# A change to a kernel

A Trainium2 kernel in raw Bass. Each change is traced through the code before it is run; then its result is given, and at the end why.

## The inputs

From the reference program:

~~~python
kernel_name = 'mk_dlrm_tower_d1_rec_r8_01dc1e'
~~~

The reference program's inputs, by name, type and shape:

~~~text
dense_ctx: float32 [1024, 16]
ids: int32 [1024, 32]
tbl_0: float32 [125000, 16]
tbl_1: float32 [1250, 16]
tbl_2: float32 [1000, 16]
tbl_3: float32 [125000, 16]
tbl_4: float32 [125000, 16]
tbl_5: float32 [1250, 16]
tbl_6: float32 [12500, 16]
tbl_7: float32 [1250, 16]
tbl_8: float32 [1000, 16]
tbl_9: float32 [1000, 16]
tbl_10: float32 [1250, 16]
tbl_11: float32 [125000, 16]
tbl_12: float32 [1250, 16]
tbl_13: float32 [12500, 16]
tbl_14: float32 [1250, 16]
tbl_15: float32 [1250, 16]
tbl_16: float32 [1000, 16]
tbl_17: float32 [1000, 16]
tbl_18: float32 [12500, 16]
tbl_19: float32 [125000, 16]
tbl_20: float32 [125000, 16]
tbl_21: float32 [1250, 16]
tbl_22: float32 [125000, 16]
tbl_23: float32 [125000, 16]
tbl_24: float32 [12500, 16]
tbl_25: float32 [125000, 16]
tbl_26: float32 [125000, 16]
tbl_27: float32 [125000, 16]
tbl_28: float32 [12500, 16]
tbl_29: float32 [125000, 16]
tbl_30: float32 [12500, 16]
tbl_31: float32 [1000, 16]
W_top1: float32 [272, 512]
b_top1: float32 [512]
W_top2: float32 [512, 256]
b_top2: float32 [256]
W_top3: float32 [256, 1]
L0_rec_W0: float32 [128, 1024]
L0_rec_b0: float32 [128]
L0_rec_W1: float32 [128, 2048]
L0_rec_b1: float32 [128]
L0_rec_W2: float32 [128, 2048]
L0_rec_b2: float32 [128]
~~~

## The kernel

This version passes the check below. Parts that the changes do not touch are left out, as marked.

~~~python
from contextlib import ExitStack
import concourse.bass as bass
from concourse import mybir
ALU = mybir.AluOpType
ACT = mybir.ActivationFunctionType
F32 = mybir.dt.float32
F32R = mybir.dt.float32r
I32 = mybir.dt.int32
U32 = mybir.dt.uint32
P = 128
FIELDS = 32
EMBED = 16
HALF = 64
QUAD = 4
COLS = QUAD * P
TILES_PER_BLOCK = EMBED // QUAD
ITEM = 2
GROUP = 4
CHUNKS = FIELDS * HALF // P
GROUPS = CHUNKS // GROUP
ITEMS = CHUNKS // ITEM
XROWS = FIELDS + FIELDS // 2
DENSE = 16
TOP1, TOP2 = 512, 256
def number(t):
    return TILES_PER_BLOCK * t[0] + t[1]
def after(t, n):
    return (t[0], t[1] + n)
def uses_of_parity(t):
    return TILES_PER_BLOCK // 2 * t[0] + t[1] // 2 + 1
TAIL = (0, -1)
SLOT = [(1, 0), (1, 1), (2, 0), (1, 2), (2, 1), (1, 3), TAIL, (0, 0), (2, 2), (1, 4), (0, 1),
        (2, 3), (1, 5), (2, 4), (1, 6), (2, 5), (1, 7), (2, 6), (2, 7)]
START = 2
WHOLE, BY_POOL, BY_DVE = range(3)
SPLIT = (BY_POOL, BY_DVE)
RING = (4, 4, 2)
RAW_RING = (None, 2, 1)
LOOKUPS_AFTER = (0, 1, 2, 1, 1, 2, 1)
def kind_of(item):
    if item[0] == 1:
        return WHOLE
    return BY_DVE if item[0] == 0 or item == (2, 6) else BY_POOL
def slot_items(n, tiles):
    tile = {0: n + 1, 1: n, 2: n - 1}
    return [x for x in SLOT if 0 <= tile[x[0]] < tiles]
def of_kind(items, kind):
    return [x for x in items if x != TAIL and kind_of(x) == kind]
class Plan:
    def __init__(self, tiles):
        self.tiles = tiles
        self.steady = [len(of_kind(SLOT, kind)) for kind in (WHOLE, *SPLIT)]
        assert all(TILES_PER_BLOCK * n % ring == 0 for n, ring in zip(self.steady, RING))
        assert all(TILES_PER_BLOCK * self.steady[kind] % RAW_RING[kind] == 0 for kind in SPLIT)
    def items(self, s):
        return slot_items(number(s), self.tiles) if isinstance(s[0], int) else SLOT
    def before(self, kind, n):
        return sum(len(of_kind(slot_items(m, self.tiles), kind)) for m in range(-1, n))
    def entry(self, s, item):
        kind = kind_of(item)
        rank = of_kind(self.items(s), kind).index(item)
        if isinstance(s[0], int):
            return self.before(kind, number(s)) + rank
        return TILES_PER_BLOCK * self.steady[kind] * s[0] + self.before(kind, s[1]) + rank
    def place(self, s, item, ring):
        kind = kind_of(item)
        if isinstance(s[0], int):
            return self.entry(s, item) % ring[kind]
        return (self.before(kind, s[1]) + of_kind(SLOT, kind).index(item)) % ring[kind]
def dlrm_tower(nc, dense_ctx, ids, tables, w_top1, b_top1, w_top2, b_top2, w_top3,
               w0, b0, w1, b1, w2, b2, xcols, out):
    batch = ids.shape[0]
    BLOCKS = batch // P
    TILES = BLOCKS * TILES_PER_BLOCK
    assert len(tables) == FIELDS
    plan = Plan(TILES)
    LAST0, LAST1, LAST2 = (0, GROUP // ITEM - 1), (1, ITEMS - 1), (2, ITEMS - 1)
    with ExitStack() as ctx:
        def sb(name, shape, dt=F32):
            return ctx.enter_context(nc.sbuf_tensor(name, shape, dt))
        def ps(name, shape):
            return ctx.enter_context(nc.psum_tensor(name, shape, F32))
        def sem(name):
            return ctx.enter_context(nc.semaphore(name))
        w0T_high = sb("w0T_high", [P, GROUP, P], F32R)
        w0T_low = sb("w0T_low", [P, GROUP, P], F32R)
        w0T_tail = sb("w0T_tail", [FIELDS, P])
        w1T = sb("w1T", [P, CHUNKS, P])
        w2T_high = sb("w2T_high", [P, CHUNKS, P], F32R)
        w2T_low = sb("w2T_low", [P, CHUNKS, P], F32R)
        wt3 = sb("wt3", [P, TOP2 // P])
        ident = sb("ident", [P, P])
        bias0 = sb("bias0", [P, 1])
# ... lines 94 to 103 left out
        four_times = sb("four_times", [P, QUAD, GROUP, FIELDS])
        xrows = sb("xrows", [XROWS, COLS])
        shifted = sb("shifted", [P, GROUP, COLS])
        shifted_tail = sb("shifted_tail", [FIELDS, COLS])
        spread = [sb(f"spread{p}", [P, CHUNKS, COLS]) for p in range(2)]
        prod = [sb(f"prod{r}", [P, ITEM, COLS]) for r in range(RING[WHOLE])]
        prod_tail = sb("prod_tail", [FIELDS, COLS])
        unsplit = [None] + [[sb(f"unsplit{kind}{r}", [P, ITEM, COLS]) for r in range(RAW_RING[kind])]
                            for kind in SPLIT]
        high = [None] + [[sb(f"high{kind}{r}", [P, ITEM, COLS], F32R) for r in range(RING[kind])]
# ... lines 114 to 120 left out
        y0 = ps("y0", [P, COLS])
        y1 = ps("y1", [P, COLS])
        y2 = [ps(f"y2_{p}", [P, COLS]) for p in range(2)]
        h0 = [ps(f"h0_{p}", [P, COLS]) for p in range(2)]
        h1 = ps("h1", [P, COLS])
        xT = ps("xT", [P, COLS])
        prep = [bank[:, :].rearrange("p (a b) -> p a b", b=P) for bank in y2]
# ... lines 128 to 133 left out
        s_top_w = sem("s_top_w")
        s_top_b = sem("s_top_b")
        s_ones = sem("s_ones")
        s_ident = sem("s_ident")
        s_neg = sem("s_neg")
        s_sym = sem("s_sym")
        s_turned = sem("s_turned")
        s_stored = sem("s_stored")
        s_w_high = sem("s_w_high")
        s_denseT = sem("s_denseT")
        s_now = sem("s_now")
        s_block = sem("s_block")
        s_looked = sem("s_looked")
        s_emb = sem("s_emb")
        s_four = sem("s_four")
        s_xT = sem("s_xT")
        s_xrows = sem("s_xrows")
        s_xcols = sem("s_xcols")
        s_shifted = sem("s_shifted")
        s_spread = [[sem(f"s_spread{p}{g}") for g in range(GROUPS)] for p in range(2)]
        s_made = [sem(f"s_made{kind}") for kind in (WHOLE, *SPLIT)]
        s_high = [None] + [sem(f"s_high{kind}") for kind in SPLIT]
        s_low = [None] + [sem(f"s_low{kind}") for kind in SPLIT]
        s_used = [sem(f"s_used{kind}") for kind in (WHOLE, *SPLIT)]
        s_tail = sem("s_tail")
        s_tail_used = sem("s_tail_used")
        s_h0 = sem("s_h0")
        s_h1 = sem("s_h1")
        s_sum0 = sem("s_sum0")
        s_sum1 = sem("s_sum1")
        s_sum2 = sem("s_sum2")
        s_fold = sem("s_fold")
        s_z = sem("s_z")
# ... lines 167 to 175 left out
        w0_dist = flat(spread[0][:, 14:16, :])
# ... lines 177 to 184 left out
        PREP_GROUPS = 2 + 2 * GROUPS
        block = ctx.enter_context(nc.Block())
        @block.sync
        def _(sp):
            sp.dma_start(ids_sb[:, :, :], ids.rearrange("(n p) f -> p n f", p=P)).then_inc(s_ids, 16)
            sp.dma_start(w0_raw, w0[:, :]).then_inc(s_w0, 16)
            sp.dma_start(w1_raw[0:HALF, :], w1[HALF:P, :]).then_inc(s_w1, 16)
            sp.dma_start(w1_raw[HALF:P, :], w1[0:HALF, :]).then_inc(s_w1, 16)
            sp.dma_start(w2_raw, w2[:, :]).then_inc(s_w2, 16)
            for to, of in ((bias0[HALF:P, :], b0[HALF:P]), (bias1[0:HALF, :], b1[HALF:P]),
                           (bias_all[0:HALF, 0:1], b0[0:HALF]), (bias_all[HALF:P, 0:1], b1[0:HALF]),
                           (bias_all[:, 1:2], b2)):
                sp.dma_start(to, of.rearrange("(p a) -> p a", a=1)).then_inc(s_biases, 16)
            def load_factors(t):
                sp.wait_ge(s_xrows, number(t) + 1)
                sp.dma_start(xcols[number(t)], xrows[:, :]).then_inc(s_xcols, 16)
                sp.wait_ge(s_xcols, 16 * (number(t) + 1))
                x = xcols[number(t)]
                for j in range(GROUP):
                    sp.dma_start(shifted[FIELDS * j:FIELDS * (j + 1), :, :],
                                 bass.AP(x.tensor, x.offset + j * COLS,
                                         [[COLS, FIELDS], [GROUP * COLS, GROUP], [1, COLS]])
                                 ).then_inc(s_shifted, 16)
                sp.dma_start(shifted_tail[:, :], x[FIELDS // 2:XROWS, :]).then_inc(s_shifted, 16)
                k = t[1]
                for g in range(GROUPS):
                    if not (isinstance(t[0], int) and number(t) < 2):
                        item = (2, GROUP // ITEM * (g + 1) - 1)
                        sp.wait_ge(s_made[kind_of(item)], plan.entry(after(t, -1), item) + 1)
                    for half in range(2):
                        sp.dma_start(spread[k % 2][HALF * half:HALF * (half + 1), GROUP * g:GROUP * (g + 1), :],
                                     bass.AP(x.tensor, x.offset + (2 * GROUP * g + half) * COLS,
                                             [[0, HALF], [2 * COLS, GROUP], [1, COLS]])
                                     ).then_inc(s_spread[k % 2][g], 16)
            sp.dma_start(wt3[:, :], w_top3.rearrange("(c p) n -> p (c n)", p=P), allow_slow_non_contiguous=True).then_inc(s_top_b, 16)
            sp.dma_start(bt1[:, :], b_top1.rearrange("(c p) -> p c", p=P), allow_slow_non_contiguous=True).then_inc(s_top_b, 16)
            sp.dma_start(bt2[:, :], b_top2.rearrange("(c p) -> p c", p=P), allow_slow_non_contiguous=True).then_inc(s_top_b, 16)
            sp.wait_ge(s_stored, PREP_GROUPS)
            load_factors((0, 0))
            load_factors((0, 1))
            load_factors((0, 2))
            with sp.Fori(0, BLOCKS - 1) as i:
                for k in range(START, START + TILES_PER_BLOCK):
                    load_factors((i, k + 1))
            load_factors((BLOCKS - 1, START + 1))
            sp.wait_ge(s_made[kind_of(LAST2)], plan.entry((BLOCKS - 1, TILES_PER_BLOCK - 1), LAST2) + 1)
            sp.dma_start(dense_raw.rearrange("p (n c) -> p n c", c=DENSE),
                         dense_ctx.rearrange("(n p) c -> p n c", p=P)).then_inc(s_dense, 16)
            sp.dma_start(wt1, w_top1[0:2 * P, :].rearrange("(c p) n -> p c n", p=P)).then_inc(s_top_w, 16)
            sp.dma_start(wt1_dense, w_top1[2 * P:2 * P + DENSE, :]).then_inc(s_top_w, 16)
            sp.dma_start(wt2, w_top2.rearrange("(c p) n -> p c n", p=P)).then_inc(s_top_w, 16)
            for n in range(2):
                sp.wait_ge(s_row, n + 1)
                sp.dma_start(out.rearrange("b a -> a b")[:, TOP1 * n:TOP1 * (n + 1)],
                             y_rows[n][0:1, :]).then_inc(s_out, 16)
            sp.wait_ge(s_out, 32)
        @block.gpsimd
        def _(pool):
            pool.memset(ident[:, :], 0.0).then_inc(s_ones, 1)
            pool.wait_ge(s_ones, 1)
            pool.affine_select(out=ident[:, :], in_=ident[:, :], compare_op=ALU.not_equal, fill=1.0,
                               base=0, pattern=[[-1, P]], channel_multiplier=1).then_inc(s_ident, 1)
            pool.wait_ge(s_ids, 16)
            def next_ids(b):
                pool.tensor_copy(ids_now[:, :], ids_sb[:, bass.ds(b, 1), :]).then_inc(s_now, 1)
                pool.wait_ge(s_now, b + 1)
                pool.sem_inc(s_block, 1)
            def begin(b):
                pool.wait_ge(s_looked, 16 * FIELDS * b)
                pool.wait_ge(s_emb, b)
                next_ids(b)
            def look_up(f):
                pool.indirect_dma_start(
                    out=looked_up[:, f, :], out_offset=None, in_=tables[f][:, :],
                    in_offset=bass.IndirectOffsetOnAxis(ap=ids_now[:, f:f + 1].bitcast(U32), axis=0),
                ).then_inc(s_looked, 16)
            def split_low(s, item):
                e, kind = plan.entry(s, item), BY_POOL
                pool.wait_ge(s_high[kind], e + 1)
                r = plan.place(s, item, RING)
                pool.tensor_tensor(low[kind][r][:, :, :], unsplit[kind][plan.place(s, item, RAW_RING)][:, :, :],
                                   high[kind][r][:, :, :].bitcast(F32), ALU.subtract).then_inc(s_low[kind], 1)
            def slot(s):
                quarter = (s[1] + 2) % TILES_PER_BLOCK
                b = s[0] + (s[1] + 2) // TILES_PER_BLOCK + 1
                left = list(range(FIELDS // TILES_PER_BLOCK)) if not isinstance(b, int) or b < BLOCKS else []
                mine = of_kind(plan.items(s), BY_POOL)
                for n, item in enumerate(mine):
                    split_low(s, item)
                    if n == 1 and left and quarter == 0:
                        begin(b)
                    if n >= 1:
                        for _ in range(LOOKUPS_AFTER[n]):
                            if left:
                                look_up(FIELDS // TILES_PER_BLOCK * quarter + left.pop(0))
                for f in left:
                    look_up(FIELDS // TILES_PER_BLOCK * quarter + f)
            next_ids(0)
            for f in range(FIELDS):
                look_up(f)
            begin(1)
            for f in range(FIELDS // TILES_PER_BLOCK):
                look_up(f)
            for k in range(-1, START):
                slot((0, k))
            with pool.Fori(0, BLOCKS - 2) as i:
                for k in range(START, START + TILES_PER_BLOCK):
                    slot((i, k))
            for k in range(START, 2 * TILES_PER_BLOCK + 1):
                slot((BLOCKS - 2, k))
        @block.tensor
        def _(pe):
            def turn(n, chunks, rows, source):
                if n >= 2:
                    pe.wait_ge(s_stored, n - 1)
                for c in range(chunks):
                    last = pe.transpose(prep[n % 2][0:rows, c, :], source(c), ident[:, :])
                last.then_inc(s_turned, 1)
            pe.wait_ge(s_ident, 1)
            pe.wait_ge(s_sym, 6)
            turn(0, GROUP, P, lambda c: w0_dist[:, P * c:P * (c + 1)])
            turn(1, 1, FIELDS, lambda c: w0_dist[:, P * GROUP:P * GROUP + FIELDS])
            pe.wait_ge(s_w1, 32)
            for g in range(GROUPS):
                turn(2 + g, GROUP, P, lambda c: w1_raw[:, P * (GROUP * g + c):P * (GROUP * g + c + 1)])
            pe.wait_ge(s_w2, 16)
            for g in range(GROUPS):
                turn(2 + GROUPS + g, GROUP, P, lambda c: w2_raw[:, P * (GROUP * g + c):P * (GROUP * g + c + 1)])
            pe.wait_ge(s_stored, PREP_GROUPS)
            def turn_x(t):
                pe.wait_ge(s_four, number(t) + 1)
                if not (isinstance(t[0], int) and number(t) == 0):
                    pe.wait_ge(s_xrows, number(t))
                    pe.wait_ge(s_made[kind_of(LAST0)], plan.entry(after(t, -2), LAST0) + 1)
                for e in range(QUAD):
                    last = pe.transpose(xT[:, P * e:P * (e + 1)],
                                        four_times[:, e, :, :].rearrange("p a f -> p (a f)"), ident[:, :])
                last.then_inc(s_xT, 1)
            def accumulator(s, layer):
                return y2[(s[1] - 1) % 2] if layer == 2 else (y0, y1)[layer]
            def begin_layer(s, layer):
                if layer == 0:
                    pe.wait_ge(s_h0, number(s) + 1)
                    pe.wait_ge(s_sum0, number(s) + 1)
                elif layer == 1:
                    pe.wait_ge(s_h1, number(s))
                    pe.wait_ge(s_sum1, number(s))
                elif not isinstance(s[0], int) or number(s) >= 2:
                    pe.wait_ge(s_sum2, number(s) - 2)
            def multiply(s, item):
                layer, n = item
                y = accumulator(s, layer)
                if item == TAIL:
                    begin_layer(s, 0)
                    pe.wait_ge(s_tail, number(s) + 2)
                    pe.matmul(y[:, :], w0T_tail[:, :], prod_tail[:, :], start=True, stop=False).then_inc(s_tail_used, 1)
                    return
                if n == 0 and layer > 0:
                    begin_layer(s, layer)
                e, kind = plan.entry(s, item), kind_of(item)
                if kind == WHOLE:
                    z = prod[plan.place(s, item, RING)]
                    pe.wait_ge(s_made[kind], e + 1)
                    for c in range(ITEM):
                        last = pe.matmul(y[:, :], w1T[:, ITEM * n + c, :], z[:, c, :], start=(n == 0 and c == 0),
                                         stop=(item == LAST1 and c == ITEM - 1))
                    last.then_inc(s_used[kind], 1)
                else:
                    z = high[kind][plan.place(s, item, RING)]
                    pe.wait_ge(s_high[kind], e + 1)
                    for c in range(ITEM):
                        for w in ((w0T_high, w0T_low) if layer == 0 else (w2T_high, w2T_low)):
                            pe.matmul(y[:, :], w[:, ITEM * n + c, :], z[:, c, :],
                                      start=(layer == 2 and n == 0 and c == 0 and w is w2T_high), stop=False)
            def multiply_low(s, item):
                layer, n = item
                kind = kind_of(item)
                z = low[kind][plan.place(s, item, RING)]
                pe.wait_ge(s_low[kind], plan.entry(s, item) + 1)
                for c in range(ITEM):
                    last = pe.matmul(accumulator(s, layer)[:, :], (w0T_high if layer == 0 else w2T_high)[:, ITEM * n + c, :],
                                     z[:, c, :], start=False, stop=(item in (LAST0, LAST2) and c == ITEM - 1))
                last.then_inc(s_used[kind], 1)
            def slot(s):
                items = plan.items(s)
                nxt = after(s, 2)
                turn_after = (2, 4) if (2, 4) in items else items[-1]
                waiting = None
                for item in items:
                    multiply(s, item)
                    if waiting:
                        multiply_low(s, waiting)
                    waiting = item if item != TAIL and kind_of(item) != WHOLE else None
                    if item == turn_after and (not isinstance(s[0], int) or number(nxt) < TILES):
                        if waiting and item == items[-1]:
                            multiply_low(s, waiting)
                            waiting = None
                        turn_x(nxt)
                if waiting:
                    multiply_low(s, waiting)
            turn_x((0, 0))
            for k in range(-1, START):
# ... lines 387 to 395 left out
            for b in range(BLOCKS):
                last = pe.transpose((y0, xT)[b // GROUP][0:DENSE, P * (b % GROUP):P * (b % GROUP + 1)],
                                    dense_raw[:, DENSE * b:DENSE * (b + 1)], ident[:, :])
            last.then_inc(s_denseT, 1)
            pe.wait_ge(s_denseT, 2)
            pe.wait_ge(s_z, 2 * BLOCKS)
            pe.wait_ge(s_top_w, 3 * 16)
            pe.wait_ge(s_top_b, 3 * 16)
            step = 0
# ... lines 405 to 416 left out
            for n in range(2):
                pe.wait_ge(s_relu, TOP1 // P * (n + 1))
                for m in range(TOP2 // P):
                    pe.wait_ge(s_relu, step - len(banks) + 1)
                    bank = banks[step % len(banks)]
                    for c in range(TOP1 // P):
                        last = pe.matmul(bank[:, :], wt2[:, c, P * m:P * (m + 1)],
                                         hidden1[:, TOP1 // P * n + c, :], start=(c == 0), stop=(c == TOP1 // P - 1))
                    last.then_inc(s_top, 1)
                    step += 1
            for n in range(2):
                pe.wait_ge(s_relu, 2 * TOP1 // P + TOP2 // P * (n + 1))
                for c in range(TOP2 // P):
                    last = pe.matmul(y2[n][0:1, :], wt3[:, c:c + 1],
                                     hidden2[:, TOP2 // P * n + c, :], start=(c == 0), stop=(c == TOP2 // P - 1))
                last.then_inc(s_top, 1)
        @block.scalar
        def _(act):
            act.wait_ge(s_biases, 5 * 16)
            def take_rows(t):
                b = t[0] + t[1] // TILES_PER_BLOCK
                act.wait_ge(s_looked, 16 * FIELDS * (b + 1))
                act.copy(emb[:, :, :], looked_up[:, :, :]).then_inc(s_emb, 1)
            def repeat_fields(t):
                q = t[1] % TILES_PER_BLOCK
                act.wait_ge(s_emb, t[0] + t[1] // TILES_PER_BLOCK + 1)
                act.wait_ge(s_xT, number(t))
                act.copy(four_times[:, :, :, :],
                         emb[:, :, QUAD * q:QUAD * (q + 1)].rearrange("p f e -> p e f").unsqueeze(2).to_broadcast(
                             [P, QUAD, GROUP, FIELDS])).then_inc(s_four, 1)
            def take_x(t):
                act.wait_ge(s_xT, number(t) + 1)
                act.wait_ge(s_xcols, 16 * number(t))
                act.copy(xrows[:, :], xT[0:XROWS, :]).then_inc(s_xrows, 1)
            def go_on(h, y, half, bias, s_h):
                lanes = slice(half * HALF, half * HALF + HALF)
                for to in (slice(0, HALF), slice(HALF, P)):
                    last = act.activation(h[to, :], y[lanes, :], ACT.Relu, bias=bias[lanes, :])
                last.then_inc(s_h, 1)
            def split_high(s, item):
                e, kind = plan.entry(s, item), kind_of(item)
                act.wait_ge(s_made[kind], e + 1)
                if not isinstance(e, int) or e >= RING[kind]:
                    act.wait_ge(s_used[kind], e - RING[kind] + 1)
                act.copy(high[kind][plan.place(s, item, RING)][:, :, :],
                         unsplit[kind][plan.place(s, item, RAW_RING)][:, :, :]).then_inc(s_high[kind], 1)
            def slot(s):
                items = plan.items(s)
                nxt = after(s, 2)
                more = not isinstance(s[0], int) or number(nxt) < TILES
                ready_after = (2, 0) if (2, 0) in items else None
                if more and not ready_after:
                    if nxt[1] % TILES_PER_BLOCK == 0:
                        take_rows(nxt)
                    repeat_fields(nxt)
                for item in items:
                    if item != TAIL and kind_of(item) != WHOLE:
                        split_high(s, item)
                    if more and item == ready_after:
                        if nxt[1] % TILES_PER_BLOCK == 0:
                            take_rows(nxt)
                        repeat_fields(nxt)
                if LAST0 in items:
                    act.wait_ge(s_used[kind_of(LAST0)], plan.entry(s, LAST0) + 1)
                    go_on(h0[(s[1] + 1) % 2], y0, 1, bias0, s_h0)
                if more:
                    take_x(nxt)
                if LAST1 in items:
                    act.wait_ge(s_used[WHOLE], plan.entry(s, LAST1) + 1)
                    if LAST2 in items:
                        act.wait_ge(s_made[kind_of(LAST2)], plan.entry(s, LAST2) + 1)
                    go_on(h1, y1, 0, bias1, s_h1)
            take_rows((0, 0))
# ... lines 490 to 522 left out
        def _(dve):
# ... lines 524 to 526 left out
            for n in range(2):
                dve.tensor_tensor(wide[:, :, FIELDS * n:FIELDS * (n + 1)], raw, raw.rearrange("p f g -> p g f"),
                                  ALU.add).then_inc(s_sym, 1)
            dve.wait_ge(s_sym, 2)
            def diagonal(ap, width, start, count):
                return bass.AP(ap.tensor, ap.offset + start, [list(ap.ap[0]), [width + 1, count]])
            H = FIELDS // 2
            dve.tensor_copy(w0_dist[:, FIELDS:FIELDS * H].rearrange("p (d f) -> p d f", f=FIELDS),
                            bass.AP(w0_wide.tensor, w0_wide.offset + 1,
                                    [list(w0_wide.ap[0]), [1, H - 1], [2 * FIELDS + 1, FIELDS]])).then_inc(s_sym, 1)
            dve.tensor_copy(w0_dist[:, 0:FIELDS], diagonal(w0_raw, FIELDS, 0, FIELDS)).then_inc(s_sym, 1)
            dve.tensor_copy(w0_dist[:, FIELDS * H:FIELDS * H + H],
                            diagonal(w0_raw, FIELDS, H, H)).then_inc(s_sym, 1)
            dve.tensor_copy(w0_dist[:, FIELDS * H + H:FIELDS * (H + 1)],
                            diagonal(w0_raw, FIELDS, H * FIELDS, H)).then_inc(s_sym, 1)
            homes = [w0T_high[:, :, :], w0T_tail[:, :]]
            homes += [w1T[:, GROUP * g:GROUP * (g + 1), :] for g in range(GROUPS)]
            homes += [w2T_high[:, GROUP * g:GROUP * (g + 1), :] for g in range(GROUPS)]
            lows = {0: w0T_low[:, :, :]}
            lows.update({2 + GROUPS + g: w2T_low[:, GROUP * g:GROUP * (g + 1), :] for g in range(GROUPS)})
            for n, home in enumerate(homes):
                dve.wait_ge(s_turned, n + 1)
                source = prep[1][0:FIELDS, 0, :] if n == 1 else prep[n % 2]
                if n in lows:
                    dve.tensor_copy(home, source).then_inc(s_w_high, 1)
                    dve.wait_ge(s_w_high, sorted(lows).index(n) + 1)
                    dve.tensor_tensor(lows[n], source, home.bitcast(F32), ALU.subtract).then_inc(s_stored, 1)
                else:
                    dve.tensor_copy(home, source).then_inc(s_stored, 1)
            dve.wait_ge(s_biases, 5 * 16)
            dve.tensor_scalar(neg_bias[:, :], bias_all[:, :], -1.0, None, ALU.mult).then_inc(s_neg, 1)
            dve.tensor_scalar(bias_sum[:, :], bias_all[:, :], float(EMBED), None, ALU.mult).then_inc(s_neg, 1)
            dve.wait_ge(s_neg, 2)
            dve.wait_ge(s_stored, PREP_GROUPS)
            def multiply(s, item):
                layer, n = item
                t = after(s, {0: 1, 1: 0, 2: -1}[layer])
                if item == TAIL:
                    dve.wait_ge(s_shifted, 16 * (GROUP + 1) * (number(t) + 1))
                    dve.wait_ge(s_xT, number(t) + 1)
                    dve.wait_ge(s_tail_used, number(t))
                    dve.tensor_tensor(prod_tail[:, :], shifted_tail[:, :], xT[0:FIELDS, :],
                                      ALU.mult).then_inc(s_tail, 1)
                    return
                x = shifted if layer == 0 else spread[t[1] % 2]
                b = (xT, h0[t[1] % 2], h1)[layer]
                if layer == 1:
                    if n == 0:
                        dve.wait_ge(s_h0, number(t) + 1)
                    if n % (GROUP // ITEM) == 0:
                        dve.wait_ge(s_spread[t[1] % 2][n // (GROUP // ITEM)], 32 * uses_of_parity(t))
                if item == (2, 0):
                    dve.wait_ge(s_h1, number(t) + 1)
                e, kind = plan.entry(s, item), kind_of(item)
                if kind == WHOLE:
                    if not isinstance(e, int) or e >= RING[kind]:
                        dve.wait_ge(s_used[kind], e - RING[kind] + 1)
                    z = prod[plan.place(s, item, RING)]
                else:
                    if not isinstance(e, int) or e >= RAW_RING[kind]:
                        dve.wait_ge(s_low[kind], e - RAW_RING[kind] + 1)
                    z = unsplit[kind][plan.place(s, item, RAW_RING)]
                dve.tensor_tensor(z[:, :, :], x[:, ITEM * n:ITEM * (n + 1), :],
                                  b[:, :].unsqueeze(1).to_broadcast([P, ITEM, COLS]), ALU.mult).then_inc(s_made[kind], 1)
            def split_low(s, item):
                e, kind = plan.entry(s, item), BY_DVE
                dve.wait_ge(s_high[kind], e + 1)
                r = plan.place(s, item, RING)
                dve.tensor_tensor(low[kind][r][:, :, :], unsplit[kind][plan.place(s, item, RAW_RING)][:, :, :],
                                  high[kind][r][:, :, :].bitcast(F32), ALU.subtract).then_inc(s_low[kind], 1)
            def add_up(acc, y, lanes, col, t, s_sum):
                if t[1] % TILES_PER_BLOCK == 0:
                    b = t[0] + t[1] // TILES_PER_BLOCK
                    if not isinstance(b, int) or b > 0:
                        dve.wait_ge(s_z, 2 * b - 1 + col)
                    dve.tensor_scalar(acc[lanes, :], y[lanes, :], neg_bias[lanes, col:col + 1], None,
                                      ALU.max).then_inc(s_sum, 1)
                else:
                    dve.wait_ge(s_sum, number(t))
                    dve.scalar_tensor_tensor(out=acc[lanes, :], in0=y[lanes, :],
                                             scalar=neg_bias[lanes, col:col + 1], in1=acc[lanes, :],
                                             op0=ALU.max, op1=ALU.add).then_inc(s_sum, 1)
            def fold(acc, z, col, t, s_sum):
                b = t[0] + t[1] // TILES_PER_BLOCK
                dve.wait_ge(s_sum, number(t) + 1)
                dve.tensor_tensor(acc[:, 0:COLS // 2], acc[:, 0:COLS // 2], acc[:, COLS // 2:COLS],
                                  ALU.add).then_inc(s_fold, 1)
                dve.wait_ge(s_fold, 2 * b + col + 1)
                dve.scalar_tensor_tensor(out=z[:, bass.ds(P * b, P)], in0=acc[:, 0:P],
                                         scalar=bias_sum[:, col:col + 1], in1=acc[:, P:2 * P],
                                         op0=ALU.add, op1=ALU.add).then_inc(s_z, 1)
            KEPT0, KEPT1, ALL = slice(0, HALF), slice(HALF, P), slice(0, P)
            def sum0(t):
                dve.wait_ge(s_used[kind_of(LAST0)], plan.entry(after(t, -1), LAST0) + 1)
                add_up(acc_kept, y0, KEPT0, 0, t, s_sum0)
            def sum1(t):
                dve.wait_ge(s_used[WHOLE], plan.entry(t, LAST1) + 1)
                add_up(acc_kept, y1, KEPT1, 0, t, s_sum1)
                if t[1] % TILES_PER_BLOCK == TILES_PER_BLOCK - 1:
                    dve.wait_ge(s_sum0, number(t) + 1)
                    fold(acc_kept, z_kept, 0, t, s_sum1)
            def sum2(t):
                dve.wait_ge(s_used[kind_of(LAST2)], plan.entry(after(t, 1), LAST2) + 1)
                add_up(acc_last, y2[t[1] % 2], ALL, 1, t, s_sum2)
                if t[1] % TILES_PER_BLOCK == TILES_PER_BLOCK - 1:
                    fold(acc_last, z_last, 1, t, s_sum2)
            def slot(s):
                waiting = None
                for item in plan.items(s):
                    mine = item != TAIL and kind_of(item) == BY_DVE
                    if waiting and mine:
                        split_low(s, waiting)
                        waiting = None
                    multiply(s, item)
                    if waiting:
                        split_low(s, waiting)
                    waiting = item if mine else None
                    if item == (2, 0):
                        sum1(after(s, -1))
                    if item == (1, 2):
                        sum0(s)
                    if item == (2, 3) and s[1] >= START:
                        sum2(after(s, -2))
                if waiting:
                    split_low(s, waiting)
            for k in range(-1, START):
                slot((0, k))
# ... lines 654 to 659 left out
TABLES = FIELDS
def kernel(**inputs):
# ... lines 662 to 666 left out
    def dram(name):
        a = np.ascontiguousarray(inputs[name])
        arrays["in_" + name] = a
        return nc.dram_tensor("in_" + name, a.shape, mybir.dt.from_np(a.dtype), kind="ExternalInput").ap()
# ... lines 671 to 673 left out
    xcols = nc.dram_tensor("xcols", (tiles, XROWS, COLS), F32, kind="Internal").ap()
    out = nc.dram_tensor("out", (batch, 1), F32, kind="ExternalOutput").ap()
# ... lines 676 to 681 left out
~~~

## The check

Each version is built for the chip and then run in the instruction-level simulator with its race detector on. The run must end, and the outputs must be finite and agree with the reference within bounds. A version can fail by a data race, a semaphore race, a deadlock, NaN or inf, wrong values, a read of memory that it has not written, or a refusal by the build. The simulator fills memory that was never written with NaN and refuses most reads of bytes that still belong to an earlier tile. The race detector takes semaphore waits and drains, with what follows from them, as order. Queue order serves between TensorE's matmuls and transposes, except in the row-tile case below; on another engine it does not order a compute instruction's write after an earlier compute instruction's read, whatever the distance. It also counts as data races, when nothing orders them, two engines on one PSUM bank and 32-partition quadrant, reads included; two matmuls from different row tiles of one tiling mode into one bank and quadrant; and two Pool instructions in which different Q7 cores both read or both write the same 16 partitions, the cores being counted from each operand's start partition. A wait on an engine's compute instruction covers its earlier compute instructions. Most reads of SBUF or PSUM bytes last written under another tensor's name are refused, padding included.

## Change 1, to the kernel above

~~~diff
--- before.py
+++ after.py
@@ -29,7 +29,7 @@
 def uses_of_parity(t):
     return TILES_PER_BLOCK // 2 * t[0] + t[1] // 2 + 1
 TAIL = (0, -1)
-SLOT = [(1, 0), (1, 1), (2, 0), (1, 2), (2, 1), (1, 3), TAIL, (0, 0), (2, 2), (1, 4), (0, 1),
+SLOT = [(1, 0), (1, 1), (2, 0), (1, 2), (2, 1), (1, 3), (0, 0), (2, 2), TAIL, (1, 4), (0, 1),
         (2, 3), (1, 5), (2, 4), (1, 6), (2, 5), (1, 7), (2, 6), (2, 7)]
 START = 2
 WHOLE, BY_POOL, BY_DVE = range(3)
@@ -84,7 +84,7 @@
             return ctx.enter_context(nc.semaphore(name))
         w0T_high = sb("w0T_high", [P, GROUP, P], F32R)
         w0T_low = sb("w0T_low", [P, GROUP, P], F32R)
-        w0T_tail = sb("w0T_tail", [FIELDS, P])
+        w0T_tail = sb("w0T_tail", [P, P], F32R)
         w1T = sb("w1T", [P, CHUNKS, P])
         w2T_high = sb("w2T_high", [P, CHUNKS, P], F32R)
         w2T_low = sb("w2T_low", [P, CHUNKS, P], F32R)
@@ -104,10 +104,12 @@
         four_times = sb("four_times", [P, QUAD, GROUP, FIELDS])
         xrows = sb("xrows", [XROWS, COLS])
         shifted = sb("shifted", [P, GROUP, COLS])
-        shifted_tail = sb("shifted_tail", [FIELDS, COLS])
+        shifted_tail = sb("shifted_tail", [P, COLS])
         spread = [sb(f"spread{p}", [P, CHUNKS, COLS]) for p in range(2)]
         prod = [sb(f"prod{r}", [P, ITEM, COLS]) for r in range(RING[WHOLE])]
-        prod_tail = sb("prod_tail", [FIELDS, COLS])
+        tail = sb("tail", [P, COLS])
+        tail_high = sb("tail_high", [P, COLS], F32R)
+        tail_parts = sb("tail_parts", [P, COLS], F32R)
         unsplit = [None] + [[sb(f"unsplit{kind}{r}", [P, ITEM, COLS]) for r in range(RAW_RING[kind])]
                             for kind in SPLIT]
         high = [None] + [[sb(f"high{kind}{r}", [P, ITEM, COLS], F32R) for r in range(RING[kind])]
@@ -134,12 +136,14 @@
         s_top_w = sem("s_top_w")
         s_top_b = sem("s_top_b")
         s_ones = sem("s_ones")
+        s_zero = sem("s_zero")
         s_ident = sem("s_ident")
         s_neg = sem("s_neg")
         s_sym = sem("s_sym")
         s_turned = sem("s_turned")
         s_stored = sem("s_stored")
         s_w_high = sem("s_w_high")
+        s_tail_w = sem("s_tail_w")
         s_denseT = sem("s_denseT")
         s_now = sem("s_now")
         s_block = sem("s_block")
@@ -150,12 +154,15 @@
         s_xrows = sem("s_xrows")
         s_xcols = sem("s_xcols")
         s_shifted = sem("s_shifted")
+        s_shifted_tail = sem("s_shifted_tail")
         s_spread = [[sem(f"s_spread{p}{g}") for g in range(GROUPS)] for p in range(2)]
         s_made = [sem(f"s_made{kind}") for kind in (WHOLE, *SPLIT)]
         s_high = [None] + [sem(f"s_high{kind}") for kind in SPLIT]
         s_low = [None] + [sem(f"s_low{kind}") for kind in SPLIT]
         s_used = [sem(f"s_used{kind}") for kind in (WHOLE, *SPLIT)]
         s_tail = sem("s_tail")
+        s_tail_high = sem("s_tail_high")
+        s_tail_low = sem("s_tail_low")
         s_tail_used = sem("s_tail_used")
         s_h0 = sem("s_h0")
         s_h1 = sem("s_h1")
@@ -205,7 +212,9 @@
                                  bass.AP(x.tensor, x.offset + j * COLS,
                                          [[COLS, FIELDS], [GROUP * COLS, GROUP], [1, COLS]])
                                  ).then_inc(s_shifted, 16)
-                sp.dma_start(shifted_tail[:, :], x[FIELDS // 2:XROWS, :]).then_inc(s_shifted, 16)
+                for j in range(GROUP):
+                    sp.dma_start(shifted_tail[FIELDS * j:FIELDS * (j + 1), :],
+                                 x[FIELDS // 2:XROWS, :]).then_inc(s_shifted_tail, 16)
                 k = t[1]
                 for g in range(GROUPS):
                     if not (isinstance(t[0], int) and number(t) < 2):
@@ -244,6 +253,7 @@
             pool.wait_ge(s_ones, 1)
             pool.affine_select(out=ident[:, :], in_=ident[:, :], compare_op=ALU.not_equal, fill=1.0,
                                base=0, pattern=[[-1, P]], channel_multiplier=1).then_inc(s_ident, 1)
+            pool.memset(tail_high[:, :].bitcast(F32), 0.0).then_inc(s_zero, 1)
             pool.wait_ge(s_ids, 16)
             def next_ids(b):
                 pool.tensor_copy(ids_now[:, :], ids_sb[:, bass.ds(b, 1), :]).then_inc(s_now, 1)
@@ -264,13 +274,23 @@
                 r = plan.place(s, item, RING)
                 pool.tensor_tensor(low[kind][r][:, :, :], unsplit[kind][plan.place(s, item, RAW_RING)][:, :, :],
                                    high[kind][r][:, :, :].bitcast(F32), ALU.subtract).then_inc(s_low[kind], 1)
+            def split_tail(s):
+                pool.wait_ge(s_tail_high, number(s) + 2)
+                pool.wait_ge(s_tail_used, number(s) + 1)
+                pool.tensor_tensor(tail_parts[:, :], tail[:, :], tail_high[:, :].bitcast(F32),
+                                   ALU.subtract).then_inc(s_tail_low, 1)
             def slot(s):
                 quarter = (s[1] + 2) % TILES_PER_BLOCK
                 b = s[0] + (s[1] + 2) // TILES_PER_BLOCK + 1
                 left = list(range(FIELDS // TILES_PER_BLOCK)) if not isinstance(b, int) or b < BLOCKS else []
-                mine = of_kind(plan.items(s), BY_POOL)
+                items = plan.items(s)
+                mine = of_kind(items, BY_POOL)
+                if TAIL in items and not mine:
+                    split_tail(s)
                 for n, item in enumerate(mine):
                     split_low(s, item)
+                    if TAIL in items and item == (2, 2):
+                        split_tail(s)
                     if n == 1 and left and quarter == 0:
                         begin(b)
                     if n >= 1:
@@ -301,9 +321,9 @@
                     last = pe.transpose(prep[n % 2][0:rows, c, :], source(c), ident[:, :])
                 last.then_inc(s_turned, 1)
             pe.wait_ge(s_ident, 1)
-            pe.wait_ge(s_sym, 6)
+            pe.wait_ge(s_sym, 7)
             turn(0, GROUP, P, lambda c: w0_dist[:, P * c:P * (c + 1)])
-            turn(1, 1, FIELDS, lambda c: w0_dist[:, P * GROUP:P * GROUP + FIELDS])
+            turn(1, 1, P, lambda c: w0_dist[:, P * GROUP:P * (GROUP + 1)])
             pe.wait_ge(s_w1, 32)
             for g in range(GROUPS):
                 turn(2 + g, GROUP, P, lambda c: w1_raw[:, P * (GROUP * g + c):P * (GROUP * g + c + 1)])
@@ -330,16 +350,11 @@
                     pe.wait_ge(s_h1, number(s))
                     pe.wait_ge(s_sum1, number(s))
                 elif not isinstance(s[0], int) or number(s) >= 2:
-                    pe.wait_ge(s_sum2, number(s) - 2)
+                    pe.wait_ge(s_sum2, number(s) - 2 + 1)
             def multiply(s, item):
                 layer, n = item
                 y = accumulator(s, layer)
-                if item == TAIL:
-                    begin_layer(s, 0)
-                    pe.wait_ge(s_tail, number(s) + 2)
-                    pe.matmul(y[:, :], w0T_tail[:, :], prod_tail[:, :], start=True, stop=False).then_inc(s_tail_used, 1)
-                    return
-                if n == 0 and layer > 0:
+                if n == 0:
                     begin_layer(s, layer)
                 e, kind = plan.entry(s, item), kind_of(item)
                 if kind == WHOLE:
@@ -355,9 +370,13 @@
                     for c in range(ITEM):
                         for w in ((w0T_high, w0T_low) if layer == 0 else (w2T_high, w2T_low)):
                             pe.matmul(y[:, :], w[:, ITEM * n + c, :], z[:, c, :],
-                                      start=(layer == 2 and n == 0 and c == 0 and w is w2T_high), stop=False)
+                                      start=(n == 0 and c == 0 and w in (w0T_high, w2T_high)), stop=False)
             def multiply_low(s, item):
                 layer, n = item
+                if item == TAIL:
+                    pe.wait_ge(s_tail_low, number(s) + 2)
+                    pe.matmul(y0[:, :], w0T_tail[:, :], tail_parts[:, :], start=False, stop=False).then_inc(s_tail_used, 1)
+                    return
                 kind = kind_of(item)
                 z = low[kind][plan.place(s, item, RING)]
                 pe.wait_ge(s_low[kind], plan.entry(s, item) + 1)
@@ -365,16 +384,19 @@
                     last = pe.matmul(accumulator(s, layer)[:, :], (w0T_high if layer == 0 else w2T_high)[:, ITEM * n + c, :],
                                      z[:, c, :], start=False, stop=(item in (LAST0, LAST2) and c == ITEM - 1))
                 last.then_inc(s_used[kind], 1)
-            def slot(s):
+            def slot(s, between={}):
                 items = plan.items(s)
                 nxt = after(s, 2)
                 turn_after = (2, 4) if (2, 4) in items else items[-1]
                 waiting = None
                 for item in items:
-                    multiply(s, item)
+                    if item != TAIL:
+                        multiply(s, item)
                     if waiting:
                         multiply_low(s, waiting)
-                    waiting = item if item != TAIL and kind_of(item) != WHOLE else None
+                    waiting = item if item == TAIL or kind_of(item) != WHOLE else None
+                    if item in between:
+                        between[item]()
                     if item == turn_after and (not isinstance(s[0], int) or number(nxt) < TILES):
                         if waiting and item == items[-1]:
                             multiply_low(s, waiting)
@@ -398,7 +420,7 @@
                                     dense_raw[:, DENSE * b:DENSE * (b + 1)], ident[:, :])
             last.then_inc(s_denseT, 1)
             pe.wait_ge(s_denseT, 2)
-            pe.wait_ge(s_z, 2 * BLOCKS)
+            pe.wait_ge(s_z, 2 * BLOCKS + 1)
             pe.wait_ge(s_top_w, 3 * 16)
             pe.wait_ge(s_top_b, 3 * 16)
             step = 0
@@ -433,6 +455,7 @@
         @block.scalar
         def _(act):
             act.wait_ge(s_biases, 5 * 16)
+            act.wait_ge(s_zero, 1)
             def take_rows(t):
                 b = t[0] + t[1] // TILES_PER_BLOCK
                 act.wait_ge(s_looked, 16 * FIELDS * (b + 1))
@@ -460,26 +483,39 @@
                     act.wait_ge(s_used[kind], e - RING[kind] + 1)
                 act.copy(high[kind][plan.place(s, item, RING)][:, :, :],
                          unsplit[kind][plan.place(s, item, RAW_RING)][:, :, :]).then_inc(s_high[kind], 1)
+            def next_h0(s):
+                act.wait_ge(s_used[kind_of(LAST0)], plan.entry(s, LAST0) + 1)
+                go_on(h0[(s[1] + 1) % 2], y0, 1, bias0, s_h0)
             def slot(s):
                 items = plan.items(s)
                 nxt = after(s, 2)
                 more = not isinstance(s[0], int) or number(nxt) < TILES
                 ready_after = (2, 0) if (2, 0) in items else None
+                h0_after = (2, 4) if (2, 4) in items else None
+                x_after = (2, 5) if (2, 5) in items else None
                 if more and not ready_after:
                     if nxt[1] % TILES_PER_BLOCK == 0:
                         take_rows(nxt)
                     repeat_fields(nxt)
                 for item in items:
-                    if item != TAIL and kind_of(item) != WHOLE:
+                    if item == TAIL:
+                        act.wait_ge(s_tail, number(s) + 2)
+                        act.wait_ge(s_tail_low, number(s) + 1)
+                        act.copy(tail[0:HALF, :].bitcast(F32R), tail[0:HALF, :])
+                        act.copy(tail_high[HALF:P, :], tail[HALF:P, :]).then_inc(s_tail_high, 1)
+                    elif kind_of(item) != WHOLE:
                         split_high(s, item)
+                    if more and item == x_after:
+                        take_x(nxt)
+                    if item == h0_after and LAST0 in items:
+                        next_h0(s)
                     if more and item == ready_after:
                         if nxt[1] % TILES_PER_BLOCK == 0:
                             take_rows(nxt)
                         repeat_fields(nxt)
-                if LAST0 in items:
-                    act.wait_ge(s_used[kind_of(LAST0)], plan.entry(s, LAST0) + 1)
-                    go_on(h0[(s[1] + 1) % 2], y0, 1, bias0, s_h0)
-                if more:
+                if h0_after is None and LAST0 in items:
+                    next_h0(s)
+                if more and x_after is None:
                     take_x(nxt)
                 if LAST1 in items:
                     act.wait_ge(s_used[WHOLE], plan.entry(s, LAST1) + 1)
@@ -539,6 +575,10 @@
                             diagonal(w0_raw, FIELDS, H, H)).then_inc(s_sym, 1)
             dve.tensor_copy(w0_dist[:, FIELDS * H + H:FIELDS * (H + 1)],
                             diagonal(w0_raw, FIELDS, H * FIELDS, H)).then_inc(s_sym, 1)
+            dve.wait_ge(s_sym, 6)
+            once = w0_dist[:, FIELDS * H:FIELDS * (H + 1)]
+            dve.tensor_copy(w0_dist[:, FIELDS * (H + 1):FIELDS * (H + GROUP)].rearrange("p (a f) -> p a f", f=FIELDS),
+                            once.unsqueeze(1).to_broadcast([P, GROUP - 1, FIELDS])).then_inc(s_sym, 1)
             homes = [w0T_high[:, :, :], w0T_tail[:, :]]
             homes += [w1T[:, GROUP * g:GROUP * (g + 1), :] for g in range(GROUPS)]
             homes += [w2T_high[:, GROUP * g:GROUP * (g + 1), :] for g in range(GROUPS)]
@@ -546,8 +586,16 @@
             lows.update({2 + GROUPS + g: w2T_low[:, GROUP * g:GROUP * (g + 1), :] for g in range(GROUPS)})
             for n, home in enumerate(homes):
                 dve.wait_ge(s_turned, n + 1)
-                source = prep[1][0:FIELDS, 0, :] if n == 1 else prep[n % 2]
-                if n in lows:
+                source = prep[1][:, 0, :] if n == 1 else prep[n % 2]
+                if n == 1:
+                    dve.tensor_copy(home, source).then_inc(s_tail_w, 1)
+                    dve.wait_ge(s_tail_w, 1)
+                    for quarter in (1, 3):
+                        lanes = slice(FIELDS * quarter, FIELDS * (quarter + 1))
+                        last = dve.tensor_tensor(w0T_tail[lanes, :], source[lanes, :],
+                                                 w0T_tail[lanes, :].bitcast(F32), ALU.subtract)
+                    last.then_inc(s_stored, 1)
+                elif n in lows:
                     dve.tensor_copy(home, source).then_inc(s_w_high, 1)
                     dve.wait_ge(s_w_high, sorted(lows).index(n) + 1)
                     dve.tensor_tensor(lows[n], source, home.bitcast(F32), ALU.subtract).then_inc(s_stored, 1)
@@ -558,15 +606,18 @@
             dve.tensor_scalar(bias_sum[:, :], bias_all[:, :], float(EMBED), None, ALU.mult).then_inc(s_neg, 1)
             dve.wait_ge(s_neg, 2)
             dve.wait_ge(s_stored, PREP_GROUPS)
+            dve.sem_inc(s_sum2, 1)
+            dve.sem_inc(s_z, 1)
             def multiply(s, item):
                 layer, n = item
                 t = after(s, {0: 1, 1: 0, 2: -1}[layer])
+                if item == (0, 0):
+                    dve.wait_ge(s_shifted, 16 * GROUP * (number(t) + 1))
+                    dve.wait_ge(s_xT, number(t) + 1)
                 if item == TAIL:
-                    dve.wait_ge(s_shifted, 16 * (GROUP + 1) * (number(t) + 1))
-                    dve.wait_ge(s_xT, number(t) + 1)
-                    dve.wait_ge(s_tail_used, number(t))
-                    dve.tensor_tensor(prod_tail[:, :], shifted_tail[:, :], xT[0:FIELDS, :],
-                                      ALU.mult).then_inc(s_tail, 1)
+                    dve.wait_ge(s_shifted_tail, 16 * GROUP * (number(t) + 1))
+                    dve.wait_ge(s_tail_low, number(t))
+                    dve.tensor_tensor(tail[:, :], shifted_tail[:, :], xT[:, :], ALU.mult).then_inc(s_tail, 1)
                     return
                 x = shifted if layer == 0 else spread[t[1] % 2]
                 b = (xT, h0[t[1] % 2], h1)[layer]
@@ -595,20 +646,22 @@
                 dve.tensor_tensor(low[kind][r][:, :, :], unsplit[kind][plan.place(s, item, RAW_RING)][:, :, :],
                                   high[kind][r][:, :, :].bitcast(F32), ALU.subtract).then_inc(s_low[kind], 1)
             def add_up(acc, y, lanes, col, t, s_sum):
+                first = 1 if s_sum is s_sum2 else 0
                 if t[1] % TILES_PER_BLOCK == 0:
                     b = t[0] + t[1] // TILES_PER_BLOCK
                     if not isinstance(b, int) or b > 0:
-                        dve.wait_ge(s_z, 2 * b - 1 + col)
+                        dve.wait_ge(s_z, 2 * b + col)
                     dve.tensor_scalar(acc[lanes, :], y[lanes, :], neg_bias[lanes, col:col + 1], None,
                                       ALU.max).then_inc(s_sum, 1)
                 else:
-                    dve.wait_ge(s_sum, number(t))
+                    dve.wait_ge(s_sum, number(t) + first)
                     dve.scalar_tensor_tensor(out=acc[lanes, :], in0=y[lanes, :],
                                              scalar=neg_bias[lanes, col:col + 1], in1=acc[lanes, :],
                                              op0=ALU.max, op1=ALU.add).then_inc(s_sum, 1)
             def fold(acc, z, col, t, s_sum):
                 b = t[0] + t[1] // TILES_PER_BLOCK
-                dve.wait_ge(s_sum, number(t) + 1)
+                first = 1 if s_sum is s_sum2 else 0
+                dve.wait_ge(s_sum, number(t) + 1 + first)
                 dve.tensor_tensor(acc[:, 0:COLS // 2], acc[:, 0:COLS // 2], acc[:, COLS // 2:COLS],
                                   ALU.add).then_inc(s_fold, 1)
                 dve.wait_ge(s_fold, 2 * b + col + 1)
@@ -622,6 +675,7 @@
             def sum1(t):
                 dve.wait_ge(s_used[WHOLE], plan.entry(t, LAST1) + 1)
                 add_up(acc_kept, y1, KEPT1, 0, t, s_sum1)
+            def fold_kept(t):
                 if t[1] % TILES_PER_BLOCK == TILES_PER_BLOCK - 1:
                     dve.wait_ge(s_sum0, number(t) + 1)
                     fold(acc_kept, z_kept, 0, t, s_sum1)
@@ -637,12 +691,14 @@
                     if waiting and mine:
                         split_low(s, waiting)
                         waiting = None
+                    if item == (2, 0):
+                        sum1(after(s, -1))
                     multiply(s, item)
                     if waiting:
                         split_low(s, waiting)
                     waiting = item if mine else None
                     if item == (2, 0):
-                        sum1(after(s, -1))
+                        fold_kept(after(s, -1))
                     if item == (1, 2):
                         sum0(s)
                     if item == (2, 3) and s[1] >= START:
~~~

### Trace

1. Hunks in order.
- `SLOT`: TAIL moves behind (0,0) and (2,2).
- `w0T_tail` becomes [128,128] F32R; `shifted_tail` [128,512]; `prod_tail` gives way to `tail`, `tail_high`, `tail_parts`. Growth is 4 KiB per partition.
- New semaphores `s_zero`, `s_tail_w`, `s_shifted_tail`, `s_tail_high`, `s_tail_low`.
- SP: four DMAs into `shifted_tail` on `s_shifted_tail`.
- Pool: memset of `tail_high`; `split_tail`.
- PE: `s_sym` 7, full-width turn 1, `s_sum2` and `s_z` waits +1, start flag on (0,0), tail matmul deferred.
- ACT: TAIL split; `take_x` after (2,5); `next_h0` after (2,4).
- DVE: fourfold `w0_dist` tail, low weights on quarters 1 and 3, `sem_inc(s_sum2, 1)` and `sem_inc(s_z, 1)`, shifted waits, `sum1` ahead of `multiply` (2,0), `fold_kept`.

2. Operands. `w0_dist` is `spread[0][:, 14:16, :]`, 1024 columns; the new copy fills 544..639 and turn 1 reads 512..639, after `s_sym` 7 (2+4+1). `tail` reads all 128 partitions of `xT`, which `turn_x` writes. The weight subtraction has one PSUM and one SBUF input, both starting at 32 or 96. `tail_high[0:64]` is zeroed by Pool and only 64..127 is rewritten; Pool reads it behind `s_tail_high`, which follows ACT's `s_zero` wait. The products are Whigh·xhigh, Wlow·xhigh, Whigh·xlow, Wlow·xlow: the full sum.

3. Tail chain for slot n, with t = n+1. DVE waits `s_tail_low` ≥ n+1 and raises `s_tail` to n+2. ACT waits `s_tail` ≥ n+2 and raises `s_tail_high` to n+2. Pool waits `s_tail_high` ≥ n+2 and `s_tail_used` ≥ n+1, and raises `s_tail_low` to n+2. PE waits n+2. For n = -1 the waits are 0, 1, 1/0, 1. ACT's in-place rounding of `tail[0:HALF]` carries no increment, but the wait on the next copy covers it. Slot -1 holds (0,0), TAIL, (0,1): PE runs multiply (0,0) with start, low (0,0), multiply (0,1), the tail matmul, low (0,1) with stop. The order holds.

4. Can SP overwrite `shifted_tail` for tile t+1 before DVE reads tile t? `load_factors` waits `s_xrows` ≥ t+2, which follows `s_xT`, and `turn_x` waits `s_made` of `LAST0` in slot t-1. DVE issues TAIL before (0,1) there, so that wait covers it, and also the rewrite of `xT`. Both DMA semaphores gain 64 per tile and are awaited at 64(t+1).

5. Two engines on a PSUM bank.
- `y1`: `sum1` now precedes multiply (2,0), and `dve.wait_ge(s_h1, number(t) + 1)` sits inside that multiply. ACT's `go_on(h1, y1, 0, ...)` reads lanes 0..63; `sum1` reads `KEPT1`, 64..127. The quadrants differ.
- `y0`: `go_on` reads 64..127, `sum0` reads 0..63; PE's restart waits `s_h0` and `s_sum0`.
- `xT`: `take_x(s+2)` reads quadrants 0 and 1. DVE's (0,0) in slot s+1 waits `s_shifted`, whose DMAs follow `s_xrows`.
- `h0`: `next_h0(s)` writes parity (s+1)%2, last read by (1,7) in slot s-1; `s_used` of `LAST0` in slot s follows DVE's later product. That orders it.

6. Cycles from the ACT reorder? `next_h0` waits PE low (0,1), issued after multiply (2,3), which needs `s_high` (2,3), earlier on ACT. `take_x` waits `turn_x`, after multiply (2,4), also split earlier. The tail matmul needs `split_tail`, placed after Pool's low (2,2), which needs only ACT's (2,2). No cycle shows.

7. `s_sum2` and `s_z`, old counts. `sum2(t)` raised `s_sum2` to number(t)+1. PE's old wait `number(s) - 2` at s = 3 is 1: tile 2 reuses `y2[0]`, so it needs `sum2(0)`. The new value s-1 equals the old plus one, and `first` shifts DVE's waits alike. `s_z`: `2 * b + col` is the old `2 * b - 1 + col` plus one, and PE's final wait is `2 * BLOCKS + 1`. The printed counts agree. DVE's epilogue (654–659) and the ACT epilogue (490–522) are left out.

8. The new first increments. `dve.sem_inc(s_sum2, 1)` is a sequencer instruction issued after `dve.wait_ge(s_stored, PREP_GROUPS)`. The Trainium skill, "PSUM — Partial Sum Buffer", states that such an increment is no completion signal and fires apart from engine work. Can a wait be met by different increments?
- s = 2: PE waits `s_sum2` ≥ 1. In the old code this was ≥ 0. The only other increment is `sum2(0)`, run at DVE item (2,3) of slot 2 (`s[1] >= START`). PE's wait stands at (2,0) of slot 2, ahead of its own multiply (2,1), and DVE's (2,3) waits `s_low` of (2,1), from Pool and ACT only. So `sum2(0)` can fire before PE passes, but it is issued on DVE after the `sem_inc`, which the sequencer executes before dispatching later instructions. The count 1 is therefore reached by `sem_inc` first.
- s = 3: wait 2 is met by `sem_inc` plus `sum2(0)`; `sum2(1)` waits `s_sum2` ≥ 2 before it runs, so it cannot supply that count.
- `sum2(4)` uses `tensor_scalar` without an `s_sum` wait but waits `s_z` ≥ 3, which follows the fold of tile 3.
- `s_z`: the wait for col 0, b = 1 is 2: `sem_inc` plus `fold_kept(3)`. The only rival, the last fold of tile 3, comes later on DVE, after that wait.

9. Does splitting `fold_kept` disturb `acc_kept`? In slot 4, DVE runs `sum1(3)`, multiply (2,0), `fold_kept(3)`, which waits `s_sum0` ≥ 4 and `s_sum1` ≥ 4. `sum0(4)` follows at (1,2) and rewrites lanes 0..63 after `s_z` ≥ 2, the fold's second instruction. `sum1(4)` in slot 5 waits the same value. `s_fold` order is kept(3), last(3) in slot 5: counts 1 and 2.

10. `tail` reuse. DVE rewrites `tail` after `s_tail_low` ≥ t, Pool's read, which follows ACT's accesses. ACT rewrites `tail_high` after `s_tail_low` ≥ n+1. Pool rewrites `tail_parts` after `s_tail_used`. Pool's operands all start at partition 0. In the weight prep, turn 3 rewrites `prep[1]` after `s_stored` ≥ 2, raised by the quarter-3 subtraction, which covers quarter 1.

11. Did TAIL's removed waits leave gaps? `begin_layer(s, 0)` now runs at (0,0), and `s_shifted` and `s_xT` moved to DVE's (0,0), which precedes TAIL. `s_tail_used` moved to Pool. All are replaced.

12. Weighing. No printed line shows an unordered access, an unwritten read or a cycle. The F32R view written over the F32 `tail`, and the Pool write to F32R `tail_parts`, rest on builder checks that the Trainium skill does not describe. The riskiest new access is `sum1` reading `y1` with no order against ACT's `go_on`; it is closed by `KEPT1 = slice(HALF, P)` against half 0. Next come the seeded semaphores, closed in step 8. The forecast is a pass.

Verdict before the run: it passes the check (chance of passing: 66 in 100).

### Result

The version passed the check.

## Why change 1 passed

A near version failed with a data race:

~~~text
RaceCondition: Serialization hazard (Pool instruction with Q7 core 4 reading SBUF partitions 64-79 then Pool instruction with Q7 core 0 reading SBUF partitions 64-79): the earlier instruction completes at semaphore $119 >= 640 and engine Pool has only waited for $119 >= 512 when the current instruction issues; two Q7 cores both reading, or both writing, the same 16 SBUF partitions at the same time can corrupt data and hang the Pool engine (seen on trn2 hardware). Make the Pool engine wait for the earlier instruction's completion before it issues the current one.
Earlier instruction:
[cut]
~~~

From that version to this one (the hunks that bear on the fault; 12 others are left out):

~~~diff
--- before.py
+++ after.py
@@ -109,4 +109,5 @@
         prod = [sb(f"prod{r}", [P, ITEM, COLS]) for r in range(RING[WHOLE])]
         tail = sb("tail", [P, COLS])
+        tail_high = sb("tail_high", [P, COLS], F32R)
         tail_parts = sb("tail_parts", [P, COLS], F32R)
         unsplit = [None] + [[sb(f"unsplit{kind}{r}", [P, ITEM, COLS]) for r in range(RAW_RING[kind])]
@@ -136,4 +137,5 @@
         s_top_b = sem("s_top_b")
         s_ones = sem("s_ones")
+        s_zero = sem("s_zero")
         s_ident = sem("s_ident")
         s_neg = sem("s_neg")
@@ -251,4 +254,5 @@
             pool.affine_select(out=ident[:, :], in_=ident[:, :], compare_op=ALU.not_equal, fill=1.0,
                                base=0, pattern=[[-1, P]], channel_multiplier=1).then_inc(s_ident, 1)
+            pool.memset(tail_high[:, :].bitcast(F32), 0.0).then_inc(s_zero, 1)
             pool.wait_ge(s_ids, 16)
             def next_ids(b):
@@ -273,5 +277,6 @@
             def split_tail(s):
                 pool.wait_ge(s_tail_high, number(s) + 2)
-                pool.tensor_tensor(tail_parts[HALF:P, :], tail[HALF:P, :], tail_parts[HALF:P, :].bitcast(F32),
+                pool.wait_ge(s_tail_used, number(s) + 1)
+                pool.tensor_tensor(tail_parts[:, :], tail[:, :], tail_high[:, :].bitcast(F32),
                                    ALU.subtract).then_inc(s_tail_low, 1)
             def slot(s):
@@ -451,4 +456,5 @@
         def _(act):
             act.wait_ge(s_biases, 5 * 16)
+            act.wait_ge(s_zero, 1)
             def take_rows(t):
                 b = t[0] + t[1] // TILES_PER_BLOCK
@@ -490,16 +501,20 @@
                     if item == TAIL:
                         act.wait_ge(s_tail, number(s) + 2)
-                        act.wait_ge(s_tail_used, number(s) + 1)
-                        act.copy(tail_parts[:, :], tail[:, :]).then_inc(s_tail_high, 1)
+                        act.wait_ge(s_tail_low, number(s) + 1)
+                        act.copy(tail[0:HALF, :].bitcast(F32R), tail[0:HALF, :])
+                        act.copy(tail_high[HALF:P, :], tail[HALF:P, :]).then_inc(s_tail_high, 1)
                     elif kind_of(item) != WHOLE:
                         split_high(s, item)
+                    if more and item == x_after:
+                        take_x(nxt)
+                    if item == h0_after and LAST0 in items:
+                        next_h0(s)
                     if more and item == ready_after:
                         if nxt[1] % TILES_PER_BLOCK == 0:
                             take_rows(nxt)
                         repeat_fields(nxt)
-                if LAST0 in items:
-                    act.wait_ge(s_used[kind_of(LAST0)], plan.entry(s, LAST0) + 1)
-                    go_on(h0[(s[1] + 1) % 2], y0, 1, bias0, s_h0)
-                if more:
+                if h0_after is None and LAST0 in items:
+                    next_h0(s)
+                if more and x_after is None:
                     take_x(nxt)
                 if LAST1 in items:
~~~

The easiest place to break was the new Pool instruction in `split_tail`. The check counts Q7 cores from each operand's start partition, and treats two Pool instructions in which different cores both read, or both write, the same 16 partitions as a race. The message states the same hazard.

The near version ran `pool.tensor_tensor(tail_parts[HALF:P, :], tail[HALF:P, :], ...)`. Its operands start at partition 64, so core 0 reads 64-79, which matches the later instruction of the message. The earlier one has core 4 on 64-79, which is an operand starting at 0. The cut message does not name it. The counts fit `s_looked`: `begin(1)` waits 16 × 32 = 512, and the eight `look_up` DMAs after it bring the count to 640. That points to the last of those lookups, which reads `ids_now` from partition 0; in the printed kernel `split_tail` of slot -1 follows it directly. The tensors need not be the same.

This version runs `pool.tensor_tensor(tail_parts[:, :], tail[:, :], tail_high[:, :].bitcast(F32), ALU.subtract)`. Every operand starts at 0, as in `split_low`, so each core keeps its own partitions.

The full width needs zeros in `tail_high[0:64]`. They come from the `pool.memset`, ordered by `act.wait_ge(s_zero, 1)` and then `s_tail_high`. ACT rounds `tail[0:HALF, :]` in place, so the subtraction passes the high part through. Pool now writes all of `tail_parts`, so `pool.wait_ge(s_tail_used, number(s) + 1)` orders that write after PE's previous read. The version was not run on a chip.

The trace in hindsight. Step 10 held the deciding fact, "Pool's operands all start at partition 0", in one line. Step 2 closed the zero fill. Step 12 ranked `y1` as riskiest and left out the Pool core hazard.

Step 8 holds. In slot 2, DVE's (2,3) is BY_POOL entry 10 and waits `s_low` ≥ 9, the low of (2,1), and Pool's low there needs `s_high` only. The counts 1 and 0 stand.

Step 7 rested on left-out epilogues. The pass settles those and the F32R builder doubts, for the build and simulator only.

To carry over. When a change adds a Pool compute instruction on a partition slice, count the Q7 cores from each operand's start partition and compare them with the neighbouring Pool instructions. If different cores land on the same 16 partitions, look for a completion wait between the two.
